# A change to a kernel

A Trainium2 kernel in raw Bass. Each change is traced through the code before it is run; then its result is given, and at the end why.

## The inputs

The reference program's inputs, by name, type and shape:

~~~text
x: float32 [8, 256, 128]
ctx_1024: float32 [8, 64, 128]
L0_attn_W_Q: float32 [16, 64, 128]
L0_attn_W_K: float32 [16, 64, 128]
L0_attn_W_V: float32 [16, 64, 128]
L0_attn_W_O: float32 [16, 128, 64]
L0_xattn_Wq: float32 [128, 128]
L0_xattn_bq: float32 [128]
L0_xattn_Wk: float32 [128, 128]
L0_xattn_bk: float32 [128]
L0_xattn_Wv: float32 [128, 128]
L0_xattn_bv: float32 [128]
L0_xattn_Wo: float32 [128, 128]
L0_xattn_bo: float32 [128]
L0_ffn_router_w: float32 [128, 14]
L0_ffn_rms_w: float32 [14, 128]
L0_ffn_w1: float32 [14, 128, 256]
L0_ffn_w2: float32 [14, 256, 128]
L0_ffn_rms_w_s: float32 [2, 128]
L0_ffn_w1_s: float32 [2, 128, 256]
L0_ffn_w2_s: float32 [2, 256, 128]
L1_attn_W_q: float32 [512, 128]
L1_attn_W_k: float32 [512, 128]
L1_attn_W_v: float32 [128, 128]
L1_attn_W_alpha_w: float32 [512, 128]
L1_attn_W_alpha_b: float32 [512]
L1_attn_W_o: float32 [128, 128]
L1_xattn_Wq: float32 [128, 128]
L1_ffn_router_w: float32 [64, 128]
L1_ffn_e_bias: float32 [64]
L1_ffn_Wg: float32 [64, 128, 64]
L1_ffn_Wu: float32 [64, 128, 64]
L1_ffn_Wd: float32 [64, 64, 128]
L1_ffn_SWg: float32 [128, 128]
L1_ffn_SWu: float32 [128, 128]
L1_ffn_SWd: float32 [128, 128]
~~~

## The kernel

This version passes the check below. Parts that the changes do not touch are left out, as marked.

~~~python
import math
from contextlib import ExitStack
import numpy as np
import concourse.bass as bass
from concourse import mybir
from concourse.alu_op_type import AluOpType as ALU
ACT = mybir.ActivationFunctionType
AX = mybir.AxisListType
F32 = mybir.dt.float32
F32R = mybir.dt.float32r
I32 = mybir.dt.int32
U32 = mybir.dt.uint32
F16 = mybir.dt.float16
ds = bass.ds
B, S, D = 8, 256, 128
N = B * S
# ... lines 17 to 19 left out
NC_ = N // CH
# ... lines 21 to 25 left out
E1, I1, K1 = 64, 64, 8
# ... lines 27 to 33 left out
def decoder_program(nc, a, out):
# ... lines 35 to 84 left out
    def sem(name):
        name = COUNTS_ON[name][0] if name in COUNTS_ON else name
        if name not in sems:
            sems[name] = ctx.enter_context(nc.semaphore(name))
        return sems[name]
# ... lines 90 to 93 left out
    with ctx:
        PS = ctx.enter_context(nc.psum_tensor("PS", [128, 8 * CH], F32))
        def bank(n, w=CH, k=1):
            return PS[:, n * CH:n * CH + (k - 1) * CH + w]
# ... lines 98 to 101 left out
        ident = sb("ident", [128, 128])
# ... lines 103 to 136 left out
        wr1_in = sb("wr1_in", [128, E1])
        wr1h = sb("wr1h", [128, 128], F32R)
        wr1l = sb("wr1l", [128, 128], F32R)
        ebias = sb("ebias", [128, E1])
# ... lines 141 to 278 left out
        PE_T = sb("PE_T", [64, N], F32, se)
        em = sb("em", [128, T], F32, se)
        el = sb("el", [128, T], F32, se)
        se.close()
        sw.close()
        sf = ExitStack()
        FL = sb("FL", [64, N], F32, sf)
        SCo = sb("SCo", [128, T, E1], F32, sf)
        SF = sb("SF", [128, T, E1], F32, sf)
        h1 = sb("h1", [128, T * 8, 4], F32, sf)
        l1 = sb("l1", [128, T * 8, 4], F32, sf)
        h2 = sb("h2", [128, T * 8, 2], F32, sf)
        l2 = sb("l2", [128, T * 8, 2], F32, sf)
        t2 = sb("t2", [128, T * 8, 2], F32, sf)
        h3 = sb("h3", [128, T * 8, 1], F32, sf)
        l3 = sb("l3", [128, T * 8, 1], F32, sf)
        t3 = sb("t3", [128, T * 8, 1], F32, sf)
        GS = sb("GS", [128, T, 12], F32, sf)
        F8 = sb("F8", [128, T, 8], F32, sf)
        FR = sb("FR", [128, T, 8], F32, sf)
        GR = sb("GR", [128, T, 12], F32, sf)
        gm = sb("gm", [128, T, 8], F32, sf)
        FM = sb("FM", [128, T, E1], F32, sf)
        FRP = sb("FRP", [128, T, E1], F32, sf)
        fs = sb("fs", [128, T], F32, sf)
        fi = sb("fi", [128, T], F32, sf)
        GI1 = sb("GI1", [128, T, 128], F32R, sf)
        SELT1 = sb("SELT1", [128, N], F32R, sf)
        W3 = [sb(f"W3_{k}", [128, 768], F32R, sf) for k in range(4)]
        W3h = [w[:, 0:384] for w in W3]
        W3l = [w[:, 384:] for w in W3]
        fsel = [sb(f"fsel{k}", [128, 2, 64], F32R, sf) for k in range(4)]
        FG = sb("FG", [128, 2, CH], F32, sf)
        FU = sb("FU", [128, 2, CH], F32, sf)
        SG16 = sb("SG16", [128, 16, CH], F32, sf)
        U4 = sb("U4", [128, 4, CH], F32, sf)
        FH = sb("FH", [128, 4, CH], F32, sf)
        FHH = sb("FHH", [128, 4, CH], F32R, sf)
        FHL = sb("FHL", [128, 4, CH], F32R, sf)
        OT1 = U4[:, :, :].rearrange("p a c -> p (a c)")
        GW = [GI1[:, :, :].rearrange("p t d -> p (t d)").bitcast(F32), sb("GW", [128, N], F32, sf)]
        sf.close()
        SG = [SG16[:, k, :] for k in range(16)]
        SF2 = SF[:, :, :].rearrange("p t e -> p (t e)")
        UE = ([U4[:, k % 4, :] for k in range(8)] + [GW[1][:, k * CH:k * CH + CH] for k in range(4)]
              + [FU[:, k, :] for k in range(2)] + [SF2[:, k * CH:k * CH + CH] for k in range(2)])
        NEG = -3e38
        SLOT_TOK = bank(7)[:, 256:256 + NT]
        RANK, TOTAL = bank(6)[:, 0:E0R * T], bank(6)[:, 256:256 + E0R * T]
# ... lines 328 to 334 stand in the diff
        xrows = nc.dram_tensor("xrows", (N, 128), F32, kind="Internal").ap()
        yrows = nc.dram_tensor("yrows", (NT * 128, 128), F32, kind="Internal").ap()
        w3s = nc.dram_tensor("w3s", (E1 // 2, 128, 768), F32, kind="Internal").ap()
        block = ctx.enter_context(nc.Block())
        def piece(q):
            r, h = q // 2, q % 2
            return (h * 128, 128) if r == 0 else (256 + h * 256, 256)
        def scores(par, q):
            r, h = q // 2, q % 2
            c = (2 * par + r) * CH + h * (128 if r == 0 else 256)
            return PS[:, c:c + (128 if r == 0 else 256)]
        PTP = bank(4, CH, 2).rearrange("p (a c) -> p a c", a=2)[:, :, 0:384]
        UB, OB = bank(6), bank(7)
        def fold_bank(n):
            return bank(4 + n % 4)
        def bias(n, w):
            return brow[:, n * 128:n * 128 + 128].rearrange("p (o d) -> p o d", o=1).to_broadcast([128, w, 128])
        def cols(start, n):
            return slice(start, start + n) if isinstance(start, int) else ds(start, n)
        def sum_bank(t):
            return bank(4 + t // 4)[:, t % 4 * 128:t % 4 * 128 + 128]
        GATES_EXP = 7
        RANKS_AT, HOT_AT = 0, {5: (0, 1), 6: (2, 3)}
        STEPS = 2 * PAIRS
        def tiles(c):
            return range(4 * c, 4 * c + 4)
        def turn(n, c):
            return NC_ * n + c + (B - NC_ if n > 2 else 0)
        def ln_stats(dve, n, c, src=None):
            for t in tiles(c):
                dve.bn_stats(st[:, t, :], src(t) if src else X[:, t, :]).then_inc(sem("ln_st"), 1)
            for t in tiles(c):
                dve.wait_ge(sem("ln_st"), T * n + t + 1)
                last = dve.bn_aggr(mv[:, t, :], st[:, t, :])
            last.then_inc(sem("ln_ag"), 1)
            if n == 1:
                dve.wait_ge(sem("ln_ag"), turn(n, c) + 1)
                dve.tensor_scalar(msx[:, tiles(c).start:tiles(c).stop], mv[:, tiles(c).start:tiles(c).stop, 1],
                                  1.0 + RMS_EPS, RMS_EPS * LN_EPS, ALU.mult, ALU.add)
            ln_shift(dve, turn(n, c), slice(4 * c, 4 * c + 4))
        def ln_shift(dve, k, cc):
            dve.wait_ge(sem("ln_ag"), k + 1)
            dve.tensor_scalar(ms[:, cc], mv[:, cc, 1], LN_EPS, None, ALU.add)
            dve.tensor_scalar(nm[:, cc], mv[:, cc, 0], -1.0, None, ALU.mult).then_inc(sem("ln_mv"), 1)
        def ln_factors(pool, n, c):
            cc, k = slice(2 * c, 2 * c + 2) if n == 2 else slice(4 * c, 4 * c + 4), turn(n, c)
            pool.wait_ge(sem("ln_mv"), k + 1)
            pool.tensor_tensor(rs[:, cc], ms[:, cc], neghalf[:, cc], ALU.pow).then_inc(sem("ln_factor"), 1)
            pool.wait_ge(sem("ln_factor"), 2 * k + 1)
            pool.tensor_tensor(nb[:, cc], nm[:, cc], rs[:, cc], ALU.mult).then_inc(sem("ln_factor"), 1)
        def ln_norm(act, n, c, src=None):
            act.wait_ge(sem("ln_factor"), 2 * turn(n, c) + 2)
            for t in tiles(c):
                act.activation(X[:, t, :], src(t) if src else X[:, t, :], ACT.Identity, scale=rs[:, t:t + 1],
                               bias=nb[:, t:t + 1]).then_inc(sem("ln_x"), 1)
        def ln_transpose(pe, n, c):
            for t in tiles(c):
                pe.wait_ge(sem("ln_x"), T * n + t + 1)
                last = pe.transpose(ln_bank(n, c)[:, t % 4 * 128:t % 4 * 128 + 128], X[:, t, :], ident[:, :])
# ... lines 394 to 432 left out
        def _(sp):
# ... lines 434 to 444 left out
            for name, dst in (("wd", wd_in), ("abias", abias), ("wo1", wo1), ("wqe", wqe), ("wr1", wr1_in),
                              ("ebias", ebias), ("wsh", wsh)):
                sp.dma_start(dst[tuple([slice(None)] * len(dst.shape))], a[name]).then_inc(sem("l1_in"), 16)
# ... lines 448 to 501 left out
            def gates_in(j, s, half):
                for e in range(2):
                    cc = slice(half * 2 * CH, half * 2 * CH + 2 * CH)
# ... lines 505 to 508 left out
            for c in range(NC_):
                sp.wait_ge(sem("coef_T"), c + 1)
                sp.dma_start(coef[:, c * CH:c * CH + CH], FL[:, c * CH:c * CH + CH]).then_inc(sem("coef_out"), 16)
# ... lines 512 to 529 left out
            with sp.Fori(2, E1 // 8 - 1) as i:
                for s in range(4):
                    next_gates(i * 4 + s, s, True)
            for s in range(4):
                next_gates(E1 // 2 - 4 + s, s, s < 2)
# ... lines 535 to 537 left out
            for r in range(2):
                sp.wait_ge(sem("last_rows"), on("last_rows", 2 * r + 2))
                tt = slice(T - 4 + 2 * r, T - 2 + 2 * r)
# ... lines 541 to 543 left out
        def _(pool):
            pool.memset(ident[:, :], 0.0).then_inc(sem("zeroed"), 1)
# ... lines 546 to 552 left out
            pool.affine_select(out=ident[:, :], in_=ident[:, :], compare_op=ALU.not_equal, fill=1.0,
# ... lines 554 to 583 left out
            def split_step(i, k):
# ... lines 585 to 592 left out
                elif r == 2:
# ... lines 594 to 622 left out
            for c in range(NC_):
                cc = slice(c * CH, c * CH + CH)
                pool.wait_ge(sem("q_elu"), 2 * c + 2)
                pool.tensor_tensor(SQ[:, cc], Q[:, cc], Q[:, cc], ALU.mult).then_inc(sem("q_sq"), 1)
            for c in range(NC_):
                cc = slice(4 * c, 4 * c + 4)
# ... lines 629 to 683 left out
            for h in range(2):
                tt = slice(8 * h, 8 * h + 8)
# ... lines 686 to 708 left out
            halves = (slice(0, 8), slice(8, 16))
            for h, tt in enumerate(halves):
                pool.wait_ge(sem("f_step"), F_RECIP * (h + 1))
                pool.tensor_tensor(SF[:, tt, :], SCo[:, tt, :], ebias[:, :].rearrange("p (o e) -> p o e", o=1)
                                   .to_broadcast([128, 8, E1]), ALU.add).then_inc(sem("f_pool"), 1)
# ... lines 714 to 726 left out
            for h, tt in enumerate(halves):
                pool.wait_ge(sem("f_step"), F_GROUPS + h)
# ... lines 729 to 732 left out
                pool.tensor_tensor(FM[:, tt, :], FM[:, tt, :], zero[:, 0:1].rearrange("p (t o) -> p t o", o=1)
                                   .to_broadcast([128, 8, E1]), ALU.add).then_inc(sem("f_pool"), 1)
# ... lines 735 to 748 left out
        def _(act):
            def fold_high(n):
                act.wait_ge(sem("fold"), n + 1)
                dst = (NVh if n < 4 else Mh)[:, n % 4 * CH:n % 4 * CH + CH]
                act.activation(dst, fold_bank(n), ACT.Copy, scale=1.0 if n < 4 else -1.0 / math.sqrt(DH)).then_inc(sem("fold_hi"), 1)
# ... lines 754 to 756 left out
            act.activation(ce[:, :, :], ck[:, :, :], ACT.Exp).then_inc(sem("ctx_act"), 1)
# ... lines 758 to 768 left out
            for b in range(B):
                src = bank(2 + b % 2)[:, b // 2 * 128:b // 2 * 128 + 128]
                act.activation(G2[:, b, :], src, ACT.Copy, scale=kn[:, b:b + 1]).then_inc(sem("ctx_act"), 1)
            def exps(g, k):
                par, slot = (k - 1) % 2, (k - 1) % 4
                for q in range(4):
                    c, w = piece(q)
                    act.wait_ge(sem("masked"), g * 4 + q + 1)
                    last = act.activation(P[:, slot, c:c + w], P[:, slot, c:c + w], ACT.Exp, scale=-1.0,
# ... lines 778 to 792 left out
            for c in range(NC_):
                act.wait_ge(sem("q_pe"), c + 1)
                act.activation(EQ[:, c * CH:c * CH + CH], bank(4 + c), ACT.Exp, bias=bq[:, 0:1]).then_inc(sem("q_act"), 1)
            for c in range(NC_):
                act.wait_ge(sem("q_pe"), NC_ + c + 1)
                act.activation(RQ[:, c * CH:c * CH + CH], bank(c), ACT.Ln, scale=float(DX)).then_inc(sem("q_act"), 1)
            for c in range(NC_):
                act.wait_ge(sem("q_act"), NC_ + c + 1)
                act.activation(RQ[:, c * CH:c * CH + CH], RQ[:, c * CH:c * CH + CH], ACT.Exp, scale=-0.5).then_inc(sem("q_act"), 1)
# ... lines 802 to 806 left out
            act.activation(KK[:, :], bank(3), ACT.Copy, scale=1.0 / math.sqrt(D)).then_inc(sem("ctx_act"), 1)
            def scaled_rows(c):
                act.wait_ge(sem("rms"), 2 * c + 2)
                for t in tiles(c):
                    act.activation(XS[:, t, :], X[:, t, :], ACT.Identity, scale=rsx[:, t:t + 1], bias=nbx[:, t:t + 1]).then_inc(sem("xs_done"), 1)
# ... lines 812 to 826 left out
            for n in range(8):
                shared_silu(n)
                if n == GATES_EXP:
                    act.wait_ge(sem("lg_sub"), 1)
                    act.activation(Lg[:, :, :], Lg[:, :, :], ACT.Exp).then_inc(sem("lg_exp"), 1)
# ... lines 832 to 835 left out
                for t in (2 * n, 2 * n + 1):
                    act.activation(X[:, t, :], X[:, t, :], ACT.Identity, scale=rs[:, t:t + 1], bias=nb[:, t:t + 1]).then_inc(sem("ln_x"), 1)
# ... lines 838 to 861 left out
            def pair_norm(b):
                act.wait_ge(sem("ln_factor"), 2 * turn(2, b) + 2)
                for t in pair(b):
                    act.activation(X[:, t, :], part(sum2(b), t) if b else X[:, t, :], ACT.Identity, scale=rs[:, t:t + 1], bias=nb[:, t:t + 1]).then_inc(sem("ln_x"), 1)
# ... lines 866 to 868 left out
            def query_and_decay(t):
# ... lines 870 to 878 left out
                act.activation(QS[:, p, :], QB, ACT.Copy, scale=1.0 / math.sqrt(64)).then_inc(sem("qs_done"), 1)
# ... lines 880 to 884 left out
            def decay_in(q, src):
                act.wait_ge(sem("ab_T"), q + 1)
                act.activation(AB[:, :, :], src[0:32, :].rearrange("p (n t) -> p n t", n=2), ACT.Copy).then_inc(sem("ab_in"), 1)
            def decay_exp(q):
                act.wait_ge(sem("ea_arg"), q + 1)
                if q:
                    act.activation(EE[:, :, :], exponents(q), ACT.Exp).then_inc(sem("e_ab"), 1)
                act.activation(exponents(q), exponents(q), ACT.Exp).then_inc(sem("e_ab"), 1)
# ... lines 893 to 910 left out
                    log_products(0)
                if b == 5:
                    decay_in(0, bank(0))
                if b == 6:
                    decay_exp(0)
                query_and_decay(2 * b + 1)
                if b == 6:
                    decay_high(0)
            first_weights(0)
            first_weights(1)
            def state_out(b):
                act.wait_ge(sem("y1_done"), b + 1)
                act.activation(X[:, 2 * b:2 * b + 2, :], y_bank(b).rearrange("p (t d) -> p t d", t=2), ACT.Copy).then_inc(sem("y_out"), 1)
            log_products(1)
            act.wait_ge(sem("signed_done"), 2)
            for g in range(B):
                if g >= 3:
                    state_out(g - 3)
                if g in (6, 7):
                    ln_norm(act, 3, g - 6)
                if g >= 2:
                    act.wait_ge(sem("scan2_done"), 2 * g - 2)
                for h in range(2):
                    act.wait_ge(sem("scan1_done"), 2 * g + h + 1)
                    act.activation(later(gb[g % 2], h), later(r0b[g % 2], h), ACT.Sign, bias=tiny[:, 0:1]).then_inc(sem("sgn_done"), 1)
                if g == 1:
                    decay_exp(1)
                if g == 2:
                    decay_high(1)
                act.wait_ge(sem("diff_done"), g + 1)
                act.activation(half(dfb[g % 2], 0), half(dfb[g % 2], 0), ACT.Abs).then_inc(sem("abs_done"), 1)
                act.wait_ge(sem("less_done"), g + 1)
                act.activation(half(dfb[g % 2], 1), state_input(1), ACT.Abs, scale=2.0).then_inc(sem("abs_done"), 1)
                if g == 0:
                    decay_in(1, bank(3))
            def rows_T(c):
                act.wait_ge(sem("ln_T"), turn(3, c) + 1)
                act.activation(XTf[:, c * CH:c * CH + CH], ln_bank(3, c), ACT.Copy).then_inc(sem("ln_hi"), 1)
            rows_T(0)
            rows_T(1)
            for b in (B - 3, B - 2, B - 1):
                state_out(b)
            ln_norm(act, 3, 2)
            rows_T(2)
            rows_T(3)
            for h in range(2):
                act.wait_ge(sem("es_step"), 6 + 2 * h)
                act.activation(SE[:, 8 * h:8 * h + 8, :], SE[:, 8 * h:8 * h + 8, :], ACT.Exp).then_inc(sem("e_act"), 1)
            for c in range(NC_):
# ... lines 960 to 973 stand in the diff
                act.wait_ge(sem("fu_ready"), k + 1)
                if 4 <= k < 8:
                    act.wait_ge(sem("f_early"), k - 3)
                if k >= 14:
                    act.wait_ge(sem("f_pool"), 4)
                act.activation(UE[k], bank(5 if k < 14 else 6), ACT.Copy).then_inc(sem("ft_done"), 1)
            for c in range(NC_):
                act.wait_ge(sem("sh_g"), on("sh_g", c + 1))
                if c >= 2:
                    act.wait_ge(sem("sh_h"), on("sh_h", c - 1))
                act.activation(FG[:, c % 2, :], bank(6), ACT.Silu).then_inc(sem("sh_sg"), 1)
                for k in EARLY[c]:
                    early_out(k)
                act.wait_ge(sem("sh_h"), on("sh_h", c + 1))
                if c >= 2:
                    act.wait_ge(sem("sh_down"), on("sh_down", c - 1))
                act.activation(FHH[:, c % 2, :], FH[:, c % 2, :], ACT.Copy).then_inc(sem("sh_hh"), 1)
            for h in range(2):
                act.wait_ge(sem("f_step"), F_STEPS - 1 + h)
                act.activation(GI1[:, 8 * h:8 * h + 8, 0:64], FM[:, 8 * h:8 * h + 8, :], ACT.Copy).then_inc(sem("f_hi"), 1)
            for c in range(NC_):
                act.wait_ge(sem("gates_T"), c + 1)
                act.activation(SELT1[:, c * CH:c * CH + CH], bank(GATE_BANKS[c]), ACT.Copy).then_inc(sem("gates_out"), 1)
            def coef_out(c):
                act.wait_ge(sem("gates_T"), NC_ + c + 1)
                act.activation(FL[:, c * CH:c * CH + CH], bank(4 + c % 2 * 2)[0:64, :], ACT.Copy).then_inc(sem("coef_T"), 1)
            def round_f(U, k):
                act.wait_ge(sem("fh_done"), U + 1)
                act.activation(FHH[:, (k - 1) % 4, :], FH[:, (k - 1) % 4, :], ACT.Copy).then_inc(sem("fhh_done"), 1)
            act.wait_ge(sem("sh_down"), on("sh_down", NC_))
            for k in range(1, 16):
                if k in (2, 3, 4, 5):
                    coef_out(k - 2)
                round_f(k, k % 8)
                if k in EARLY_LATE:
                    early_out(EARLY_LATE[k])
            with act.Fori(2, E1 // 4) as i:
                for k in range(8):
                    U = i * 8 + k
                    act.wait_ge(sem("ft_done"), U + 1)
                    act.wait_ge(sem("g_ready"), U + 1)
                    act.activation(FG[:, k % 2, :], bank(4 + k % 2), ACT.Silu).then_inc(sem("fg_done"), 1)
                    round_f(U, k)
            def final_sum(c):
                act.wait_ge(sem("fdown_done"), E1 * 2 + 7 + c)
                act.activation(OT1[:, c * CH:c * CH + CH], bank(c), ACT.Copy).then_inc(sem("sums_out"), 1)
            final_sum(0)
            final_sum(1)
            round_f(E1 * 2, 0)
# ... lines 1023 to 1027 left out
        def _(dve):
            dve.wait_ge(sem("consts"), 7)
            dve.memset(sel2[:, 64:72].bitcast(F32), 0.0)
            dve.tensor_tensor(sel2[:, 0:64], ident[:, 0:64], ident[:, 64:128], ALU.add).then_inc(sem("sel2_done"), 1)
            dve.tensor_reduce(halfones[:, :], ident[:, :].rearrange("p (a c) -> p a c", a=2), AX.X, ALU.add).then_inc(sem("halves"), 1)
            by_head = lambda n: bank(n).rearrange("p (a d) -> p a d", a=4)
            def fold_rest(n):
                dve.wait_ge(sem("fold_hi"), n + 1)
                cols = slice(n % 4 * CH, n % 4 * CH + CH)
# ... lines 1037 to 1075 left out
            def mask_and_max(g, k):
# ... lines 1077 to 1079 left out
                for q in range(4):
                    c, w = piece(q)
                    dve.tensor_tensor_reduce(out=P[:, slot, c:c + w], in0=scores(par, q), in1=cmask[:, 256 - w:256],
                                             scale=1.0, scalar=3e38, op0=ALU.add, op1=ALU.min,
# ... lines 1084 to 1121 left out
            for c in range(NC_):
                cc = slice(c * CH, c * CH + CH)
# ... lines 1124 to 1134 left out
            dve.tensor_copy(wr1h[:, 0:E1], wr1_in[:, :]).then_inc(sem("wr1"), 1)
# ... lines 1136 to 1140 left out
            dve.tensor_tensor(wr1l[:, 0:E1], wr1_in[:, :], wr1h[:, 0:E1].bitcast(F32), ALU.subtract).then_inc(sem("l1_split"), 1)
# ... lines 1142 to 1144 left out
            for c in range(NC_):
                cc = slice(c * CH, c * CH + CH)
# ... lines 1147 to 1163 left out
            for c in range(2, NC_):
                dve.wait_ge(sem("rms"), 2 * c + 2)
                for t in tiles(c):
# ... lines 1167 to 1176 left out
            def choose(c):
                cc = slice(4 * c, 4 * c + 4)
                dve.wait_ge(sem("logits_T"), c + 1)
                done(dve.tensor_copy(G20[:, cc, 0:E0R], bank(4 + c, 4 * E0R).rearrange("p (t e) -> p t e", e=E0R)))
                after_last()
                for t in tiles(c):
# ... lines 1183 to 1187 left out
                for t in tiles(c):
# ... lines 1189 to 1195 left out
            def gates_step(n):
                if n == 0:
                    done(dve.tensor_tensor(Lg[:, :, :], G20[:, :, 0:E0R], M8[:, :, 0:1].to_broadcast([128, T, E0R]), ALU.subtract))
                elif n == 1:
# ... lines 1200 to 1202 left out
                elif n == 2:
                    dve.wait_ge(sem("lg_exp"), 1)
                    done(dve.tensor_reduce(lm[:, :], Lg[:, :, :], AX.X, ALU.add))
                elif n == 3:
                    after_last()
                    done(dve.reciprocal(lz[:, :], lm[:, :]))
                elif n == 4:
                    after_last()
                    done(dve.tensor_tensor(Lg[:, :, :], Lg[:, :, :], bt(lz[:, :], E0R), ALU.mult))
                elif n == 5:
                    after_last()
                    done(dve.tensor_tensor(Lg[:, :, :], Lg[:, :, :], by_tile(chosen[:, :, :]), ALU.mult))
                elif n == 6:
                    after_last()
                    done(dve.tensor_reduce(lm[:, :], Lg[:, :, :], AX.X, ALU.add))
                elif n == 7:
                    after_last()
                    done(dve.tensor_scalar(lm[:, :], lm[:, :], 1e-9, None, ALU.add))
                elif n == 8:
                    after_last()
                    done(dve.reciprocal(lz[:, :], lm[:, :]))
                elif n == 9:
                    after_last()
                    done(dve.tensor_tensor(Lg[:, :, :], Lg[:, :, :], bt(lz[:, :], E0R), ALU.mult))
                else:
# ... lines 1228 to 1231 left out
                    elif n == 1:
# ... lines 1233 to 1276 left out
            for s in range(2):
# ... lines 1278 to 1282 left out
                for h in range(2):
                    tt = slice(8 * h, 8 * h + 8)
# ... lines 1285 to 1294 left out
            def gate_matrix(t):
                for s in range(2):
                    dve.tensor_scalar(eqP[:, s, t, :], ident[:, :], gAB[:, s, t:t + 1], None, ALU.mult).then_inc(sem("diag_done"), 1)
# ... lines 1298 to 1323 left out
            dve.tensor_scalar(less_half[:, :], ident[:, :], -0.5, None, ALU.mult).then_inc(sem("sel32_done"), 1)
            dve.tensor_tensor(sel32[:, :], ident[0:64, 0:32], ident[0:64, 32:64], ALU.add).then_inc(sem("sel32_done"), 1)
            def pair_stats(b):
# ... lines 1327 to 1342 left out
                ln_shift(dve, turn(2, b), slice(2 * b, 2 * b + 2))
            def pair_lo(b):
                bb = slice(b * S, b * S + S)
# ... lines 1346 to 1444 left out
            def floor_scan(g, h):
# ... lines 1446 to 1449 left out
                elif h:
# ... lines 1451 to 1457 left out
            def state_stats(b):
# ... lines 1459 to 1464 left out
                if b % 2:
                    last.then_inc(sem("ln_ag"), 1)
                    ln_shift(dve, turn(3, b // 2), slice(2 * b - 2, 2 * b + 2))
            for g in range(B):
# ... lines 1469 to 1475 left out
                if g:
# ... lines 1477 to 1479 left out
                    elif g == 2:
# ... lines 1481 to 1506 left out
            def row_reduce(h, after, op):
                tt = slice(8 * h, 8 * h + 8)
                dve.wait_ge(sem("es_step"), after)
                dve.tensor_reduce(em[:, tt], SE[:, tt, :], AX.X, op).then_inc(sem("es_step"), 1)
            def less_maximum(h, after):
                tt = slice(8 * h, 8 * h + 8)
                dve.wait_ge(sem("es_step"), after)
                dve.tensor_tensor(SE[:, tt, :], SE[:, tt, :], em[:, tt].rearrange("p (t o) -> p t o", o=1).to_broadcast([128, 8, SC]),
                                  ALU.subtract).then_inc(sem("es_step"), 1)
            def last_norm():
                dve.wait_ge(sem("ln_factor"), 2 * turn(3, 3) + 2)
                dve.wait_ge(sem("ln_x"), 3 * T + 12)
                for t in tiles(3):
                    dve.tensor_scalar(X[:, t, :], X[:, t, :], rs[:, t:t + 1], nb[:, t:t + 1], ALU.mult, ALU.add).then_inc(sem("ln_x"), 1)
            masked_scores(0)
            row_reduce(0, 2, ALU.max)
            last_norm()
            masked_scores(1)
            less_maximum(0, 3)
            row_reduce(1, 5, ALU.max)
            less_maximum(1, 7)
            for h in range(2):
                dve.wait_ge(sem("e_act"), h + 1)
                row_reduce(h, 8 + 2 * h, ALU.add)
                dve.wait_ge(sem("es_step"), 9 + 2 * h)
                dve.reciprocal(el[:, 8 * h:8 * h + 8], em[:, 8 * h:8 * h + 8]).then_inc(sem("es_step"), 1)
            for c in range(NC_):
                dve.wait_ge(sem("e_pe"), NC_ + c + 1)
                add_bank(c, 4 + c)
                dve.wait_ge(sem("x_added"), NC_ + c + 1)
                ln_stats(dve, 4, c)
            for c in range(NC_):
                ln_lo(dve, 4, c)
            count = [0]
            last_step = [0, 0]
            dve.wait_ge(sem("f_init"), 3)
            def step(ops, pool_steps=0):
                for h in range(2):
                    if pool_steps:
                        dve.wait_ge(sem("f_pool"), pool_steps + h)
                    else:
                        dve.wait_ge(sem("f_step"), last_step[h])
                    tt = slice(8 * h, 8 * h + 8)
                    last = [op(tt) for op in ops][-1]
                    last.then_inc(sem("f_step"), 1)
                    count[0] += 1
                    last_step[h] = count[0]
            def by_tile(op):
                return lambda tt: [op(t) for t in range(tt.start, tt.stop)][-1]
            def shared_hidden(c):
                dve.wait_ge(sem("sh_u"), on("sh_u", c + 1))
                dve.wait_ge(sem("sh_sg"), on("sh_sg", c + 1))
                if c >= 2:
                    dve.wait_ge(sem("sh_hl"), on("sh_hl", c - 1))
                    dve.wait_ge(sem("sh_hh"), on("sh_hh", c - 1))
                dve.tensor_tensor(FH[:, c % 2, :], FG[:, c % 2, :], bank(7), ALU.mult).then_inc(sem("sh_h"), 1)
            gr = lambda x, tt: x[:, 8 * tt.start:8 * tt.stop, :]
# ... lines 1564 to 1574 stand in the diff
            step([lambda tt: dve.tensor_tensor(gr(h1, tt), g8(SF, tt)[:, :, 0:4], g8(SF, tt)[:, :, 4:8], ALU.max),
                  lambda tt: dve.tensor_tensor(gr(l1, tt), g8(SF, tt)[:, :, 0:4], g8(SF, tt)[:, :, 4:8], ALU.min)], pool_steps=1)
            step([lambda tt: dve.tensor_tensor(gr(h2, tt), gr(h1, tt)[:, :, 0:2], gr(h1, tt)[:, :, 2:4], ALU.max),
                  lambda tt: dve.tensor_tensor(gr(t2, tt), gr(h1, tt)[:, :, 0:2], gr(h1, tt)[:, :, 2:4], ALU.min),
                  lambda tt: dve.tensor_tensor(gr(l2, tt), gr(l1, tt)[:, :, 0:2], gr(l1, tt)[:, :, 2:4], ALU.max)])
            step([lambda tt: dve.tensor_tensor(gr(l2, tt), gr(l2, tt), gr(t2, tt), ALU.max)])
            step([lambda tt: dve.tensor_tensor(gr(h3, tt), gr(h2, tt)[:, :, 0:1], gr(h2, tt)[:, :, 1:2], ALU.max),
                  lambda tt: dve.tensor_tensor(gr(t3, tt), gr(h2, tt)[:, :, 0:1], gr(h2, tt)[:, :, 1:2], ALU.min),
                  lambda tt: dve.tensor_tensor(gr(l3, tt), gr(l2, tt)[:, :, 0:1], gr(l2, tt)[:, :, 1:2], ALU.max)])
            step([lambda tt: dve.tensor_tensor(gr(l3, tt), gr(l3, tt), gr(t3, tt), ALU.max)])
            step([lambda tt: dve.tensor_tensor(GS[:, tt, 0:8], tg(h3, tt), tg(l3, tt), ALU.add)])
            step([by_tile(lambda t: dve.max(F8[:, t, :], GS[:, t, 0:8]))])
            shared_hidden(1)
            step([lambda tt: dve.tensor_copy(FR[:, tt, 0:4], F8[:, tt, 0:4])])
            step([by_tile(lambda t: dve.match_replace(GR[:, t, :], FR[:, t, :], GS[:, t, :], -NEG))])
            step([lambda tt: dve.tensor_scalar(gm[:, tt, :], GR[:, tt, 0:8], 2.9e38, None, ALU.is_ge)])
            shared_hidden(2)
            step([by_tile(lambda t: dve.max(F8[:, t, :], FM[:, t, :]))], pool_steps=3)
            step([by_tile(lambda t: dve.match_replace(FRP[:, t, :], F8[:, t, :], FM[:, t, :], NEG))])
            shared_hidden(3)
            step([lambda tt: dve.scalar_tensor_tensor(FM[:, tt, :], FRP[:, tt, :], -2.9e38, SCo[:, tt, :], ALU.is_le, ALU.mult)])
            step([lambda tt: dve.tensor_reduce(fs[:, tt], FM[:, tt, :], AX.X, ALU.add)])
            step([lambda tt: dve.tensor_scalar(fs[:, tt], fs[:, tt], 1e-20, None, ALU.add)])
            step([lambda tt: dve.reciprocal(fi[:, tt], fs[:, tt])])
            step([lambda tt: dve.tensor_scalar(fi[:, tt], fi[:, tt], 2.5, None, ALU.mult)])
            step([lambda tt: dve.tensor_tensor(FM[:, tt, :], FM[:, tt, :], b8(fi[:, tt], E1), ALU.mult)])
            def rest_f(U, k):
                dve.wait_ge(sem("fhh_done"), U + 1)
                dve.tensor_tensor(FHL[:, (k - 1) % 4, :], FH[:, (k - 1) % 4, :], FHH[:, (k - 1) % 4, :].bitcast(F32),
                                  ALU.subtract).then_inc(sem("fhl_done"), 1)
            dve.wait_ge(sem("sh_hl"), on("sh_hl", NC_))
            dve.wait_ge(sem("sh_hh"), on("sh_hh", NC_))
            dve.wait_ge(sem("sh_down"), on("sh_down", NC_))
            for k in range(16):
                dve.wait_ge(sem("f_early"), k + 1)
                dve.wait_ge(sem("fgb_ready"), k + 1)
                dve.tensor_tensor(FH[:, k % 4, :], SG[k], bank(GATE_BANKS[k % 2]), ALU.mult).then_inc(sem("fh_done"), 1)
                if k:
                    rest_f(k, k)
            with dve.Fori(2, E1 // 4) as i:
                for k in range(8):
                    U = i * 8 + k
                    dve.wait_ge(sem("fg_done"), U + 3)
                    dve.wait_ge(sem("fu_ready"), U + 1)
                    dve.tensor_tensor(FU[:, k % 2, :], FG[:, k % 2, :], bank(6 + k % 2), ALU.mult).then_inc(sem("ft_done"), 1)
                    rest_f(U, k)
                    dve.wait_ge(sem("ft_done"), U + 3)
                    s, c = k // 4, k % 4
                    dve.wait_ge(sem(f"gates_in{s}{c // 2}"), i * 32 - 32)
                    dve.tensor_tensor(FH[:, k % 4, :], FU[:, k % 2, :], GW[s][:, c * CH:c * CH + CH], ALU.mult).then_inc(sem("fh_done"), 1)
            rest_f(E1 * 2, 0)
# ... lines 1626 to 1629 left out
            for t in tiles(NC_ - 1):
                dve.tensor_scalar(X[:, t, :], sum_bank(t), rs[:, t:t + 1], nb[:, t:t + 1], ALU.mult, ALU.add).then_inc(sem("last_rows"), 1)
        @block.tensor
        def _(pe):
# ... lines 1634 to 1637 left out
            def fold(n):
# ... lines 1639 to 1642 left out
                for h in range(4):
                    for m in range(2):
                        rows, p = slice(m * 64, m * 64 + 64), n % 4 // 2 * 4 + h
# ... lines 1646 to 1666 left out
            for b in range(B):
                r = slice(b % 2 * 64, b % 2 * 64 + 64)
# ... lines 1669 to 1677 left out
            def project_u(g, k):
                b, p = k // PAIRS, k % PAIRS
                for h in range(2):
                    w = slice((2 * p + h) * 128, (2 * p + h) * 128 + 128)
                    last = mm3(UB[:, h * S:h * S + S], (Mh[:, w], Ml[:, w]), (xh[b][:, :], xl[b][:, :]))
                last.then_inc(sem("u_ready"), 1)
            def transposes(g, k):
# ... lines 1685 to 1687 left out
                for h in range(2):
                    for j, c in enumerate((h * 128, 256 + h * 256, 384 + h * 256)):
                        last = pe.transpose(bank(4 + h)[:, j * 128:j * 128 + 128], P[:, slot, c:c + 128], ident[:, :])
# ... lines 1691 to 1731 left out
            def project_query(c):
                cc = slice(c * CH, c * CH + CH)
# ... lines 1734 to 1748 left out
            for c in range(NC_):
                pe.wait_ge(sem("q_done"), c + 1)
                for t in tiles(c):
# ... lines 1752 to 1759 left out
            def gate_logits(c):
                pe.wait_ge(sem("ln_hi"), NC_ + c + 1)
                pe.wait_ge(sem("x_added"), c + 1)
                for t in tiles(c):
                    last = pe.matmul(bank(4 + c)[:, t % 4 * E0R:t % 4 * E0R + E0R], XTs[:, t * 128:t * 128 + 128], wr_in[:, :], start=True, stop=True)
                last.then_inc(sem("logits_T"), 1)
            pe.wait_ge(sem("wr_in"), 16)
            def scaled_rows_T(c):
                for t in tiles(c):
                    pe.wait_ge(sem("xs_late" if c >= 2 else "xs_done"), t % 8 + 1)
                    last = pe.transpose(ln_bank(1, c)[:, t % 4 * 128:t % 4 * 128 + 128], XS[:, t, :], ident[:, :])
                last.then_inc(sem("ln_T"), 1)
            for _ in range(14):
                pe.matmul(bank(0)[:, 0:128], ident[:, :], ident[:, :], start=True, stop=True)
            in_turn(scaled_rows_T, gate_logits, 1)
            def residual():
                for t in range(T):
                    pe.matmul(bank(t // 4)[:, t % 4 * 128:t % 4 * 128 + 128], X[:, t, :], ident[:, :],
# ... lines 1778 to 1794 left out
            def shared_T(c, b):
                pe.wait_ge(sem("sums_out"), c + 1)
                for t in tiles(c):
                    last = pe.transpose(bank(b)[:, t % 4 * 128:t % 4 * 128 + 128], OT[:, t * 128:t * 128 + 128], ident[:, :])
# ... lines 1799 to 1823 left out
            def gather_T(j):
# ... lines 1825 to 1829 left out
                pe.transpose(slot_xT, XG[j % RING][:, :], ident[:, :]).then_inc(sem("xt_ready"), 1)
# ... lines 1831 to 1837 left out
            def hidden_T(j):
# ... lines 1839 to 1841 left out
                pe.transpose(slot_hT[:, 0:128], hS[j % 2][:, 0:128], ident[:, :])
                pe.transpose(slot_hT[:, 128:256], hS[j % 2][:, 128:256], ident[:, :]).then_inc(sem("ht_ready"), 1)
# ... lines 1844 to 1875 left out
            def pair_sum(b):
# ... lines 1877 to 1881 left out
                pe.matmul(sum2(b), ident[:, :], X[:, 2 * b:2 * b + 2, :].rearrange("p t d -> p (t d)"), start=True, stop=False, skip_group_check=True)
# ... lines 1883 to 1886 left out
            def pair_T(b):
# ... lines 1888 to 1890 left out
                for t in pair(b):
                    last = pe.transpose(part(XT2, t), X[:, t, :], ident[:, :])
                last.then_inc(sem("ln_T"), 1)
            def values(b):
                bb, w = slice(b * S, b * S + S), slice(3 * CH, 3 * CH + 128)
                pe.wait_ge(sem("ln_lo"), NC_ + b + 1)
                mm3(XT2, (wdh[:, w], wdl[:, w]), (XTh[:, bb], XTl[:, bb])).then_inc(sem("dv_ready"), 1)
            def token_products(t):
                p, tok_cols = t % 2, slice(t * 128, t * 128 + 128)
                for n, dst, what, free, lag in ((2, bank(6 + p), "dz_ready", "z_pos", 2), (0, QB, "dq_ready", "qs_done", 1), (1, bank(2 + p), "dk_ready", "pr_done", 2)):
                    if t >= lag:
                        pe.wait_ge(sem(free), t - lag + 1)
                    w = slice(n * CH, n * CH + CH)
# ... lines 1904 to 1906 left out
            def decays_T(q, dst):
                pe.wait_ge(sem("log_sum"), 2 * q + 2)
                for r in range(2):
                    for n, c in ((0, S), (1, 0)):
                        last = pe.transpose(dst[0:32, c + r * 128:c + r * 128 + 128], ABs[:, q, r, n, :, :].rearrange("p b h -> p (b h)"), ident[:, :])
# ... lines 1912 to 1934 left out
            def inputs_out(g, h):
# ... lines 1936 to 1939 left out
                elif g:
# ... lines 1941 to 1945 left out
            def weights_out(g, h, first=False):
# ... lines 1947 to 1949 left out
                elif 2 * g + h >= 1:
# ... lines 1951 to 1956 left out
            def states_product(g):
# ... lines 1958 to 1960 left out
                for r in range(2):
                    y = y_bank(g)[:, r * 128:r * 128 + 128]
                    pe.matmul(y, ident[:, :], X[:, 2 * g + r, :], start=r == 0, stop=False, skip_group_check=True)
# ... lines 1964 to 1993 left out
            def busy(n):
                for _ in range(n):
                    pe.matmul(bank(2)[:, 384:512], ident[:, :], ident[:, :], start=False, stop=True, skip_group_check=True)
# ... lines 1997 to 2028 left out
                last.then_inc(sem("w_bc"), 1)
            def last_product():
                g = B - 1
                pe.wait_ge(sem("y_out"), g - 1)
                y = [y_bank(g)[:, r * 128:r * 128 + 128] for r in range(2)]
                for r in range(2):
                    pe.matmul(y[r], ident[:, :], X[:, 2 * g + r, :], start=r == 0, stop=False, skip_group_check=True)
                for half_ in range(2):
                    pe.wait_ge(sem("sum_done"), on("sum_done", half_ + 1))
                    for r in range(2):
                        for h in range(4 * half_, 4 * half_ + 4):
                            last = pe.matmul(y[r], r0b[g % 2][:, h * S + r * 128:h * S + r * 128 + 128], wo1[:, :],
                                             start=False, stop=h == H1 - 1, skip_group_check=True)
                last.then_inc(sem("y1_done"), 1)
            weights_out(B - 1, 0)
            last_weights()
            floors_product(B - 2)
            last_product()
            def context_scores(c):
                pe.wait_ge(sem("ln_hi"), turn(3, c) + 1)
                for t in tiles(c):
                    b = t // 2
                    last = pe.matmul(bank(4 + t // 8)[:, t % 8 * SC:t % 8 * SC + SC], XTf[:, t * 128:t * 128 + 128],
                                     KK[:, b * SC:b * SC + SC], start=True, stop=True)
                last.then_inc(sem("es_ready"), 1)
            def keep_clock(n, b):
                for _ in range(n):
                    pe.matmul(bank(b)[:, 0:128], ident[:, :], ident[:, :], start=True, stop=True)
            for c in range(2):
                context_scores(c)
            pe.wait_ge(sem("y_out"), B)
            keep_clock(3, 7)
            ln_transpose(pe, 3, 2)
            ln_transpose(pe, 3, 3)
            context_scores(2)
            context_scores(3)
            keep_clock(20, 7)
            for t in range(T):
                pe.wait_ge(sem("e_prob"), t // 8 + 1)
                last = pe.transpose(bank(t // 4)[0:64, t % 4 * 128:t % 4 * 128 + 128], SE[:, t, :], ident[:, :])
                if t % 4 == 3:
                    last.then_inc(sem("e_pe"), 1)
            for t in range(T):
                pe.wait_ge(sem("e_act"), 2 + t // 4 + 1)
                last = pe.matmul(bank(4 + t // 4)[:, t % 4 * 128:t % 4 * 128 + 128], PE_T[:, t * 128:t * 128 + 128], vE[:, t // 2, :],
                                 start=True, stop=True)
                if t % 4 == 3:
                    last.then_inc(sem("e_pe"), 1)
            def router_logits(c):
# ... lines 2078 to 2092 stand in the diff
            def shared_down(c):
                pe.wait_ge(sem("sh_hl"), on("sh_hl", c + 1))
                mm3(bank(c), (wshh[:, 256:384], wshl[:, 256:384]), (FHH[:, c % 2, :], FHL[:, c % 2, :]),
                    start=False, skip=True).then_inc(sem("sh_down"), 1)
            def gate_product(k):
                s, c = k // 4 % 4, k % 4
                return (W3h[s][:, 0:128], W3l[s][:, 0:128]), (XTh[:, c * CH:c * CH + CH], XTl[:, c * CH:c * CH + CH])
            def up_product(k):
                s, c = k // 4 % 4, k % 4
                return (W3h[s][:, 128:256], W3l[s][:, 128:256]), (XTh[:, c * CH:c * CH + CH], XTl[:, c * CH:c * CH + CH])
# ... lines 2103 to 2109 stand in the diff
                mm3(bank(5 if k < 14 else 6), *up_product(k)).then_inc(sem("fu_ready"), 1)
            for c in range(NC_):
                cc = slice(c * CH, c * CH + CH)
                if c:
                    pe.wait_ge(sem("sh_sg"), on("sh_sg", c))
                mm3(bank(6), (wshh[:, 0:128], wshl[:, 0:128]), (XTh[:, cc], XTl[:, cc])).then_inc(sem("sh_g"), 1)
                if c:
                    pe.wait_ge(sem("sh_h"), on("sh_h", c))
                mm3(bank(7), (wshh[:, 128:256], wshl[:, 128:256]), (XTh[:, cc], XTl[:, cc])).then_inc(sem("sh_u"), 1)
                for k in EARLY[c]:
                    early_unit(k)
                if c:
                    shared_down(c - 1)
            shared_down(NC_ - 1)
            pe.wait_ge(sem("sh_h"), on("sh_h", NC_))
            pe.wait_ge(sem("ft_done"), 14 + 2)
            for t in range(T):
                pe.wait_ge(sem("gates_split"), 1 + t // 8)
                last = pe.transpose(bank(GATE_BANKS[t // 4])[:, t % 4 * 128:t % 4 * 128 + 128], GI1[:, t, :].bitcast(F32), ident[:, :])
                if t % 4 == 3:
                    last.then_inc(sem("gates_T"), 1)
            def coef_back(c):
                if c >= 2:
                    pe.wait_ge(sem("coef_T"), c - 1)
                for t in tiles(c):
                    last = pe.transpose(bank(4 + c % 2 * 2)[0:64, t % 4 * 128:t % 4 * 128 + 128], FM[:, t, :], ident[:, :])
                last.then_inc(sem("gates_T"), 1)
            def f_down(U, k):
                s, c = (k - 3) // 4 % 4, (k - 3) % 4
                pe.wait_ge(sem("fhl_done"), U)
                mm3(bank(c), (W3h[s][:, 256:384], W3l[s][:, 256:384]), (FHH[:, (k - 3) % 4, :], FHL[:, (k - 3) % 4, :]),
                    start=False, skip=True).then_inc(sem("fdown_done"), 1)
            def gate_weights(k):
                s, c = k // 4, k % 4
                if k < 4:
                    pe.wait_ge(sem("gates_out"), k + 1)
                if k >= 2:
                    pe.wait_ge(sem("fh_done"), k)
                pe.matmul(bank(GATE_BANKS[k % 2]), fsel[s][:, :, :].rearrange("p e i -> p (e i)"), SELT1[:, c * CH:c * CH + CH],
                          start=True, stop=True).then_inc(sem("fgb_ready"), 1)
            pe.wait_ge(sem("f_sel"), 4)
            for k in range(16):
                gate_weights(k)
                if k == 1:
                    pe.wait_ge(sem("gates_out"), NC_)
                    pe.wait_ge(sem("f_step"), F_STEPS)
                    coef_back(0)
                    coef_back(1)
                if k >= 3:
                    f_down(k, k)
                if k in (2, 3):
                    coef_back(k)
                if k + 1 in EARLY_LATE:
                    pe.wait_ge(sem("coef_T"), NC_)
                    early_unit(EARLY_LATE[k + 1])
            def expert_unit(i, k):
                U, s = i * 16 + k, k // 4
                if k % 4 == 0:
# ... lines 2168 to 2175 left out
            with pe.Fori(1, E1 // 8) as i:
                for k in range(16):
                    expert_unit(i, k)
            def final_T(c):
                pe.wait_ge(sem("sums_out"), NC_ + c + 1)
                for t in tiles(c):
                    last = pe.transpose(bank(4 + c)[:, t % 4 * 128:t % 4 * 128 + 128], OT1[:, t * 128:t * 128 + 128], ident[:, :])
                last.then_inc(sem("sums_T"), 1)
            f_down(E1 * 2, 0)
            f_down(E1 * 2 + 1, 1)
            pe.wait_ge(sem("fg_done"), E1 * 2 + 2)
            pe.wait_ge(sem("ft_done"), E1 * 2 + 2)
            final_T(0)
            final_T(1)
            f_down(E1 * 2 + 2, 2)
            final_T(2)
            final_T(3)
def host_layout(v):
    f = np.ascontiguousarray
    x, c = v["x"].reshape(N, D), v["ctx_1024"].reshape(B * SC, D)
    tiles = lambda m: m.reshape(-1, 128, m.shape[-1]).transpose(1, 0, 2)
    lay = lambda *m: np.stack(m, axis=1)
    rows = lambda m: m.reshape(2, 2, 4, DH, D).transpose(1, 3, 0, 2, 4).reshape(128, PAIRS, D)
    both = lambda n: np.concatenate([v["L0_ffn_" + n + "_s"], v["L0_ffn_" + n]])
    return {k: f(m) for k, m in {
        "x": tiles(x), "xT": x.T, "ctxT": c.T,
# ... lines 2202 to 2211 left out
        "wr1": v["L1_ffn_router_w"].T, "ebias": np.broadcast_to(v["L1_ffn_e_bias"][None], (128, E1)),
        "wsh": np.concatenate([v["L1_ffn_S" + n] for n in ("Wg", "Wu", "Wd")], axis=1),
        "w3": np.concatenate([v["L1_ffn_" + n].reshape(E1 // 2, 2, D, I1).transpose(0, 2, 1, 3).reshape(E1 // 2, D, 128)
                              for n in ("Wg", "Wu")] + [v["L1_ffn_Wd"].reshape(E1 // 2, 128, D)], axis=2),
# ... lines 2216 to 2227 left out
~~~

## The check

Each version is built for the chip and then run in the instruction-level simulator with its race detector on. The run must end, and the outputs must be finite and agree with the reference within bounds. A version can fail by a data race, a semaphore race, a deadlock, NaN or inf, wrong values, a read of memory that it has not written, or a refusal by the build. The simulator fills memory that was never written with NaN and refuses most reads of bytes that still belong to an earlier tile.

## Change 1, to the kernel above

~~~diff
--- before.py
+++ after.py
@@ -328,7 +328,7 @@
         EARLY = ((0, 1, 2, 3), (4, 5, 6, 7), (8, 9, 10, 11), (12, 13))
         EARLY_LATE = {7: 14, 9: 15}
         GATE_BANKS = (5, 7, 4, 6)
-        F_STEPS, F_RECIP, F_GROUPS = 40, 2, 23
+        F_STEPS, F_RECIP, F_GROUPS = 44, 4, 27
         decay = nc.dram_tensor("decay", (B * H1, S), F32, kind="Internal").ap()
         coef = nc.dram_tensor("coef", (E1, N), F32, kind="Internal").ap()
         w12f = nc.dram_tensor("w12f", (E0, 128, 2 * HID), F32, kind="Internal").ap()
@@ -960,14 +960,17 @@
                 act.wait_ge(sem("e_pe"), c + 1)
                 act.activation(PE_T[:, c * CH:c * CH + CH], bank(c)[0:64, :], ACT.Copy).then_inc(sem("e_act"), 1)
             in_turn(lambda c: ln_norm(act, 4, c), lambda c: ln_hi(act, 4, c), 1)
+            def logits_exp(c):
+                act.wait_ge(sem("logits_T"), NC_ + c + 1)
+                src = bank(4 + c // 2)[:, c % 2 * 256:c % 2 * 256 + 256]
+                act.activation(SCo[:, 4 * c:4 * c + 4, :], src.rearrange("p (t e) -> p t e", e=E1), ACT.Exp,
+                               scale=-1.0).then_inc(sem("f_exp"), 1)
             for c in range(NC_):
                 act.wait_ge(sem("router_T"), c + 1)
                 act.activation(FL[:, c * CH:c * CH + CH], bank(4 + c)[0:64, :], ACT.Copy).then_inc(sem("router_out"), 1)
-                if c % 2:
-                    h = c // 2
-                    act.wait_ge(sem("logits_T"), NC_ + h + 1)
-                    act.activation(SCo[:, 8 * h:8 * h + 8, :], bank(4 + h).rearrange("p (t e) -> p t e", e=E1), ACT.Exp,
-                                   scale=-1.0).then_inc(sem("f_exp"), 1)
+                if c:
+                    logits_exp(c - 1)
+            logits_exp(NC_ - 1)
             def early_out(k):
                 act.wait_ge(sem("g_ready"), k + 1)
                 act.activation(SG[k], bank(4), ACT.Silu).then_inc(sem("fg_done"), 1)
@@ -1564,11 +1567,11 @@
             g8 = lambda x, tt: x[:, tt, :].rearrange("p t (g e) -> p (t g) e", e=8)
             tg = lambda x, tt: gr(x, tt).rearrange("p (t g) o -> p t (g o)", g=8)
             b8 = lambda v, w: v.rearrange("p (t o) -> p t o", o=1).to_broadcast([128, 8, w])
-            for h in range(2):
-                tt = slice(8 * h, 8 * h + 8)
-                dve.wait_ge(sem("f_exp"), h + 1)
+            for c in range(NC_):
+                tt = slice(4 * c, 4 * c + 4)
+                dve.wait_ge(sem("f_exp"), c + 1)
                 dve.tensor_scalar(SCo[:, tt, :], SCo[:, tt, :], 1.0, None, ALU.add).then_inc(sem("f_step"), 1)
-                dve.wait_ge(sem("f_step"), 2 * h + 1)
+                dve.wait_ge(sem("f_step"), 2 * c + 1)
                 dve.reciprocal(SCo[:, tt, :], SCo[:, tt, :]).then_inc(sem("f_step"), 1)
                 count[0] += 2
             shared_hidden(0)
@@ -2078,15 +2081,18 @@
                 cc = slice(c * CH, c * CH + CH)
                 pe.wait_ge(sem("ln_lo"), NC_ + B + c + 1)
                 mm3(bank(4 + c), (wr1h[:, :], wr1l[:, :]), (XTh[:, cc], XTl[:, cc])).then_inc(sem("router_T"), 1)
-            def logits_by_token(h):
-                pe.wait_ge(sem("router_out"), 2 * h + 2)
-                for t in range(8 * h, 8 * h + 8):
-                    last = pe.transpose(bank(4 + h)[:, t % 8 * E1:t % 8 * E1 + E1], FL[:, t * 128:t * 128 + 128], ident[0:64, 0:64])
+            def logits_by_token(c):
+                pe.wait_ge(sem("router_out"), max(c, c // 2 + 1) + 1)
+                for t in tiles(c):
+                    last = pe.transpose(bank(4 + c // 2)[:, t % 8 * E1:t % 8 * E1 + E1], FL[:, t * 128:t * 128 + 128], ident[0:64, 0:64])
                 last.then_inc(sem("logits_T"), 1)
             def router_step(c):
                 router_logits(c)
-                if c % 2:
-                    logits_by_token(c // 2)
+                if c == 1:
+                    logits_by_token(0)
+                elif c == NC_ - 1:
+                    for n in range(1, NC_):
+                        logits_by_token(n)
             keep_clock(5, 0)
             in_turn(lambda c: ln_transpose(pe, 4, c), router_step, 2)
             residual()
@@ -2103,7 +2109,7 @@
             def early_unit(k):
                 if k % 4 == 0:
                     pe.wait_ge(sem(f"w3_in{k // 4}"), 16)
-                pe.wait_ge(sem("f_exp"), 2)
+                pe.wait_ge(sem("f_exp"), NC_)
                 pe.wait_ge(sem("fg_done"), k + 2)
                 mm3(bank(4), *gate_product(k)).then_inc(sem("g_ready"), 1)
                 pe.wait_ge(sem("ft_done"), k + 2)
~~~

### Trace

**1. The diff, hunk by hunk.**
- Constants: `F_STEPS, F_RECIP, F_GROUPS` go from 40, 2, 23 to 44, 4, 27; these are thresholds on `f_step`.
- ACT: new `logits_exp(c)` reads a 256-column half of bank 4 or 5 into `SCo[:, 4c:4c+4, :]` and increments `f_exp`. Four calls replace two, each one trip behind the copy into `FL`.
- DVE: the sigmoid tail runs per chunk (4 tiles) over `SCo`, on `f_exp` and `f_step`.
- PE: `logits_by_token` runs per chunk. It writes half of bank `4 + c // 2`, waits on `router_out` and increments `logits_T`. Chunk 0 is called at router step 1, chunks 1 to 3 at step 3.
- PE `early_unit`: `f_exp` threshold 2 becomes `NC_`.

`tiles(c)` over T = 16 tiles (N = 2048) gives NC_ = 4 and CH = 512.

**2. Do the new constants agree with the increments?** The DVE loop makes 2 increments in each of 4 trips: 8. From the `h1` step to the last `FM` step there are 18 `step` calls, two increments each: 36. The total is 44, equal to `F_STEPS`. The `gm` step is the tenth, so its first half is increment 8 + 18 + 1 = 27, equal to `F_GROUPS`. Pool waits for `F_RECIP * (h + 1)` = 4 and 8. Count 4 means chunks 0 and 1, which are tiles 0 to 7, and that is what `SF[:, tt, :]` reads at h = 0. `count[0] += 2` over four trips gives 8, so the later `last_step` values stay right. Closed.

**3. The DVE chunk loop.** For c = 0 `f_exp` ≥ 1, add makes `f_step` 1, wait 1, reciprocal makes 2. For c = 3 `f_exp` ≥ 4, add makes 7, wait 7, reciprocal makes 8. Each reciprocal waits for its own add through `dve.wait_ge(sem("f_step"), 2 * c + 1)`, so the same-engine read after write is covered. ACT increments `f_exp` once per chunk after writing exactly those four tiles. Closed.

**4. Does `logits_T` still count right?** `gate_logits` makes 4 increments earlier; the new calls make 5, 6, 7, 8 for c = 0 to 3. `logits_exp(c)` waits for `NC_ + c + 1`, the same numbers. Shapes: 4 tiles × 64 = 256 columns; `t % 8 * E1` puts chunk 1 at 256 to 511 of bank 4 and chunk 3 at 256 to 511 of bank 5. `logits_exp` reads offset `c % 2 * 256`. These match.

**5. Are the `FL` reads and the reuse of banks 4 and 5 covered?** The threshold `max(c, c // 2 + 1) + 1` gives 2, 2, 3, 4 for c = 0, 1, 2, 3. Chunk c reads `FL` columns written by copy c, needing `router_out` ≥ c + 1: 1, 2, 3, 4, all met. Bank 4 held router chunk 0, copied out at count 1; bank 5 held chunk 1, copied out at count 2. The old contents are read before being overwritten. Closed.

**6. Can PE and ACT wait on each other for ever?** ACT order: copy 0, copy 1, exp 0 (needs `logits_T` 5), copy 2, exp 1 (needs 6), copy 3, exp 2 (7), exp 3 (8). PE order: router 0, router 1, by-token 0 (needs `router_out` 2), router 2, router 3, by-token 1 (2), by-token 2 (3), by-token 3 (4).
By-token 0 follows copy 1, which precedes exp 0. By-token 1 needs only copy 1, so exp 1 gets its 6; then copy 3 runs and by-token 3 gets its 4. `router_T` 3 and 4 come from router 2 and 3, which wait on `ln_lo` only; DVE issues its `ln_lo` loop before any `f_exp` wait. No cycle.

**7. Does a PE write now share a bank with an ACT read?** Before, each bank was filled by one call of eight transposes with one increment, and ACT read the whole bank afterwards. Now each bank is filled in two calls, with the reader of the first half free to start between them. The Trainium skill's PSUM page says a TensorE write and a ScalarE read in one bank and quadrant at once collide even at disjoint columns, and that semaphores must guard by bank.

Bank 4: exp 0 reads columns 0 to 255 on all 128 partitions once `logits_T` is 5. By-token 1 writes columns 256 to 511 on the same partitions. Its only wait is `router_out` ≥ 2, incremented by copy 1, which precedes exp 0 on ACT. The router products of chunks 2 and 3 stand between on PE, but they wait on nothing that exp 0 signals. Nothing orders exp 0 before by-token 1; only time separates them.

**8. The same question for bank 5.** By-token 2 writes columns 0 to 255 after `router_out` ≥ 3 and makes `logits_T` 7. By-token 3 then waits for `router_out` ≥ 4, the increment of
`act.activation(FL[:, c * CH:c * CH + CH], bank(4 + c)[0:64, :], ACT.Copy).then_inc(sem("router_out"), 1)`
at c = 3. The very next ACT instruction is exp 2, reading `bank(5)[:, 0:256]` and needing `logits_T` 7.

By-token 2 needs copy 2 only, so it can finish while ACT does exp 1 and copy 3. Then the completion of copy 3 releases by-token 3 on PE just as ACT goes on to exp 2. Both work on bank 5, all four quadrants: PE writes columns 256 to 511, ACT reads 0 to 255. If by-token 2 is still running, its increment releases exp 2 while PE goes straight into by-token 3. Either way the two are released together. A ScalarE read of 256 columns takes about 0.2 µs plus 0.833 ns per element by the skill's ScalarE page, some 0.4 µs, ample for the four transposes to fall inside it.

**9. Is there another edge that could order them?** By-token 3 has no wait on `f_exp`; the first PE wait on that semaphore printed after it is in `early_unit`, `pe.wait_ge(sem("f_exp"), NC_)`. `logits_exp(2)` waits for 7, not 8, so it does not wait for by-token 3 either. No edge exists in either direction. Byte ranges are disjoint, so the values themselves are not overwritten; the fault is the bank access.

**10. The remaining places.** `early_unit` writes banks 4 and 5 only after `f_exp` ≥ 4, when all four exps have read them. The shared gate and up products write banks 6 and 7 after PE has passed `router_out` ≥ 4, so copies 2 and 3 are done. `SCo` is first written after the same events as before (`router_out` 2 on ACT, `logits_T` 5). No new tensor is allocated, and the Exp activation with an immediate scale from PSUM to SBUF keeps its earlier form.

**11. Weighing.** Counts, thresholds, data dependences and termination hold. The fault is steps 7 to 9: TensorE writes one half of a PSUM bank with no order against ScalarE reading the other half. In bank 4 it is possible; in bank 5 one event releases both sides, so an overlap is to be expected, and it comes before any output. What remains in favour of a pass is a detector that compares only bytes, since the column ranges do not meet. The forecast is a PSUM bank conflict between `logits_by_token` and `logits_exp`.

Verdict before the run: it fails with a data race (chance of passing: 22 in 100).

### Result

The version failed with a data race.

~~~text
PsumBankConflict: PSUM bank conflict (core 0): Activation READ(PS) and the earlier PE WRITE(PS) both use PSUM bank 4, partitions 0-31, and nothing orders them: the earlier instruction is PE instruction #3092 and engine Activation is only synchronized with PE instructions through #3082.
Prior Instruction I-8675 :  PE Matmult out=[dt.float32@PS_set+2496:[[4096, 128], [1, 64]]] in=[dt.float32@ident_set:[[128, 64], [1, 64]], dt.float32@FL_set+896:[[2048, 64], [1, 128]]] start_tensor_calc=True stop_tensor_calc=True is_transpose=True tile_size=(64, 128) tile_position=(0, 0)  update:S[logits_T]++1
Current Instruction I-2730 : ACT Activation wait:S[logits_T]>=5 out=[dt.float32@SCo_set:[[1024, 128], [1, 256]]] in=[dt.float32@PS_set+2048:[[4096, 128], [1, 256]], 0, -1, 0] func=ActivationFunctionType.Exp  update:S[f_exp]++1
~~~

## Trying a fix

Step 7 found this: `I-8675` writes tile 7 at `PS` +2496, bank 4, while `I-2730` reads from +2048 after `logits_T` 5; PE #3092 lies beyond #3082. Separate banks `4 + c` also cure step 8; banks 6 and 7 then need an `f_exp` wait before reuse.

~~~diff
--- before.py
+++ after.py
@@ -963,5 +963,5 @@
             def logits_exp(c):
                 act.wait_ge(sem("logits_T"), NC_ + c + 1)
-                src = bank(4 + c // 2)[:, c % 2 * 256:c % 2 * 256 + 256]
+                src = bank(4 + c, 4 * E1)
                 act.activation(SCo[:, 4 * c:4 * c + 4, :], src.rearrange("p (t e) -> p t e", e=E1), ACT.Exp,
                                scale=-1.0).then_inc(sem("f_exp"), 1)
@@ -2085,5 +2085,5 @@
                 pe.wait_ge(sem("router_out"), max(c, c // 2 + 1) + 1)
                 for t in tiles(c):
-                    last = pe.transpose(bank(4 + c // 2)[:, t % 8 * E1:t % 8 * E1 + E1], FL[:, t * 128:t * 128 + 128], ident[0:64, 0:64])
+                    last = pe.transpose(bank(4 + c)[:, t % 4 * E1:t % 4 * E1 + E1], FL[:, t * 128:t * 128 + 128], ident[0:64, 0:64])
                 last.then_inc(sem("logits_T"), 1)
             def router_step(c):
@@ -2115,4 +2115,5 @@
                 pe.wait_ge(sem("ft_done"), k + 2)
                 mm3(bank(5 if k < 14 else 6), *up_product(k)).then_inc(sem("fu_ready"), 1)
+            pe.wait_ge(sem("f_exp"), NC_)
             for c in range(NC_):
                 cc = slice(c * CH, c * CH + CH)
~~~

Each chunk's transposes fill a bank that only copy c read before, and `router_out` 2, 2, 3, 4 covers those copies. Exp c reads that bank alone. The new wait keeps the shared products off banks 6 and 7 until all four exps finish; those need only `logits_T` up to 8, issued earlier, so no cycle forms. The remaining risk is a left-out user of banks 6 or 7, or a fault hidden behind the first. A pass is likely. Chance of passing: 88 in 100.

The patched version passed the check.

The run confirms the separate banks with the `f_exp` wait as one patch, not each hunk alone, and it was not run on a chip. The fault is cured. The first product into bank 6 now waits for all four exps, though bank 6 needs three, so that overlap is given up. "a bank that only copy c read before" is too wide: the `EQ` activation read `bank(4 + c)` earlier.

## Why change 1 failed

The deciding rule is the PSUM page's: an access by TensorE and one by ScalarE to the same bank and quadrant must be ordered, whichever columns they touch. In the kernel before the change, one increment followed all eight transposes of a bank, so the reader waited for every write to it. If the two overlap on a chip, the PSUM page gives `PSUM_COLLISION` and, mostly, wrong read data.

The trace in hindsight. The forecast was right, and step 7 decided it, with exactly the pair that the message names in bank 4. Step 11 ranked bank 5 as the likelier place; the report is on bank 4, and no run reported the bank 5 pair. The remaining doubt of step 11, a detector that compares only bytes, is settled by the message, since columns 0 to 255 and 448 to 511 do not meet. The bank 5 pair of step 8 is absent from the patched version, where chunks 2 and 3 use banks 6 and 7. The counts of step 2 recompute: 8 + 36 = 44, and 8 + 18 + 1 = 27.

To carry over. When one PSUM bank's fill is split into several calls with a semaphore increment each, check that a reader released by the first increment is ordered against the later TensorE writes to the same bank and quadrant, even where the columns are disjoint.
